# A change to a kernel

A Trainium2 kernel in raw Bass. Each change is traced through the code before it is run; then its result is given, and at the end why.

## The inputs

From the reference program:

~~~python
kernel_name = 'mk_gnn_preln_d1_gnn_r64_02fad3'
_drawn_inputs = setup_inputs
def setup_inputs(seed: int=0):
    np.random.seed(seed)
    _w = jnp.asarray
    def _rec_inputs():
        import jax
        import jax.numpy as jnp
        _gk = jax.random.key(seed)
        x = -0.000929 + 1 * jax.random.normal(jax.random.fold_in(_gk, 1), (100000, 32), jnp.float32)
        src = jax.random.randint(jax.random.fold_in(_gk, 2), (25000,), 0, 100000, jnp.int32)
        dst = jax.random.randint(jax.random.fold_in(_gk, 3), (25000,), 0, 100000, jnp.int32)
        _o = jnp.argsort(dst, stable=True)
        src = src[_o]
        dst = dst[_o]
        edge_attr_4 = 0.00086875 + 0.999764 * jax.random.normal(jax.random.fold_in(_gk, 11), (25000, 4), jnp.float32)
        edge_attr_8 = jax.random.uniform(jax.random.fold_in(_gk, 12), (25000, 8), jnp.float32, 0.0, 1)
        return (x, src, dst, edge_attr_4, edge_attr_8)
    x, src, dst, edge_attr_4, edge_attr_8 = _rec_inputs()
    def _L0_gnn_setup():
        import jax, jax.numpy as jnp
        import numpy as np
        N = 512
        E = 8192
        MUL = 8
        NB = 8
        HR = 64
        NTP = 4 * MUL * MUL
        AVG_NEI = 16.0
        INV_SQRT3 = 1.0 / np.sqrt(3.0)
        ALPHA = 1.0 / np.sqrt(2.0 * MUL)
        key = jax.random.key(seed)
        ks = jax.random.split(key, 12)
        h = jax.random.normal(ks[0], (N, 4 * MUL), jnp.float32)
        edge_index = jax.random.randint(ks[1], (2, E), 0, N)
        edge_sh = jax.random.normal(ks[2], (E, 4), jnp.float32)
        edge_radial = jax.random.uniform(ks[3], (E, NB), jnp.float32)
        def lin(k, fi, fo):
            return (jax.random.normal(k, (fi, fo), jnp.float32) / np.sqrt(fi)).astype(jnp.float32)
        W1 = lin(ks[4], NB, HR)
        b1 = jnp.zeros((HR,), jnp.float32)
        W2 = lin(ks[5], HR, HR)
        b2 = jnp.zeros((HR,), jnp.float32)
        W3 = lin(ks[6], HR, NTP)
        b3 = jnp.zeros((NTP,), jnp.float32)
        Ws = jax.random.normal(ks[7], (MUL, MUL), jnp.float32)
        Wv = jax.random.normal(ks[8], (MUL, MUL), jnp.float32)
        return dict(h=h, edge_index=edge_index, edge_sh=edge_sh, edge_radial=edge_radial, n_atoms=N, W1=W1, b1=b1, W2=W2, b2=b2, W3=W3, b3=b3, Ws=Ws, Wv=Wv)
    _L0_gnn_all = _L0_gnn_setup()
    _L0_gnn_in = {k: v for k, v in _L0_gnn_all.items() if k in ('W1', 'b1', 'W2', 'b2', 'W3', 'b3', 'Ws', 'Wv')}
    del _L0_gnn_all
    return {'x': x, 'src': src, 'dst': dst, 'edge_attr_4': edge_attr_4, 'edge_attr_8': edge_attr_8, 'L0_gnn_W1': _L0_gnn_in['W1'], 'L0_gnn_b1': _L0_gnn_in['b1'], 'L0_gnn_W2': _L0_gnn_in['W2'], 'L0_gnn_b2': _L0_gnn_in['b2'], 'L0_gnn_W3': _L0_gnn_in['W3'], 'L0_gnn_b3': _L0_gnn_in['b3'], 'L0_gnn_Ws': _L0_gnn_in['Ws'], 'L0_gnn_Wv': _L0_gnn_in['Wv']}
def setup_inputs(seed=0):
    import zlib
    import numpy as np
    out = dict(_drawn_inputs(seed))
    spreads = {'L0_gnn_b1': (0.0, 0.8), 'L0_gnn_b2': (0.0, 2.0), 'L0_gnn_b3': (0.0, 2.0)}
    factors = {'edge_attr_4': 3.787,
     'edge_attr_8': 8.0,
     'L0_gnn_W1': 4.731,
     'L0_gnn_W2': 4.337,
     'L0_gnn_W3': 3.972,
     'L0_gnn_Ws': 8.0,
     'L0_gnn_Wv': 6.018}
    for name, (base, spread) in spreads.items():
        noise = np.random.default_rng([zlib.crc32(name.encode()), seed]).standard_normal(out[name].shape)
        drawn = base * np.exp(spread * noise) if base else spread * noise
        out[name] = jnp.asarray(drawn.astype(out[name].dtype))
    for name, factor in factors.items():
        out[name] = (out[name] * factor).astype(out[name].dtype)
    return out
~~~

## The kernel

This version passes the check below. Parts that the changes do not touch are left out, as marked.

~~~python
import numpy as np
import concourse.bass as bass
from concourse import mybir
from contextlib import ExitStack
def gnn_layer(nc, x, src, dst, edge_sh, edge_radial, W1, b1, W2, b2, W3, b3, Ws, Wv, out):
    f32, bf16, i32 = mybir.dt.float32, mybir.dt.bfloat16, mybir.dt.int32
    ALU = mybir.AluOpType
    ACT = mybir.ActivationFunctionType
    X = mybir.AxisListType.X
    ds = bass.ds
    P = 128
    N, D = x.shape
    E = src.shape[0]
    MUL = Ws.shape[0]
    NB, HR = W1.shape
    NTP = W3.shape[1]
    EPS = 1e-5
    SCALE = float(1.0 / np.sqrt(2.0 * MUL) / np.sqrt(16.0))
    INV_SQRT3 = float(1.0 / np.sqrt(3.0))
    SELF = float(1.0 / np.sqrt(MUL))
    R = 16
    FULL = N // (P * R)
    CH = [(c * P * R, P, R) for c in range(FULL)]
# ... lines 24 to 28 left out
    NCH = len(CH)
    XS = 8
    DBODY = 8
    DLOOP = FULL // DBODY
    T = E // P
    TAIL = E - T * P
    UT, BT = 8, 4
    NU = T // UT
    NQ = 2 * NU + 1
    assert T + 1 == NU * UT + BT and TAIL > 0
    EARLY = NU // 2
    assert EARLY * 4 == FULL
    DR = D + 1
    BW = BT * P
    HL = (NU // 2 - 2) // 2
    NS = 4
# ... lines 45 to 50 left out
    with ctx:
        def sb(name, shape, dt=f32):
            return ctx.enter_context(nc.sbuf_tensor(name, shape, dt))
        def sem(name):
            return ctx.enter_context(nc.semaphore(name))
# ... lines 56 to 78 left out
        xin = sb("xin", [P, XS, R * D])
# ... lines 80 to 83 left out
        nsum = sb("nsum", [P, 2, R])
# ... lines 85 to 90 left out
        gc = sb("gc", [P, UT * D])
# ... lines 92 to 118 left out
        ps = ctx.enter_context(nc.psum_tensor("ps", [P, 8 * 512], f32))
        def bank(b, n=1):
            return ps[:, b * 512:(b + n) * 512]
# ... lines 122 to 139 left out
        x_loaded = [sem(f"x_loaded{i}") for i in range(XS)]
# ... lines 141 to 144 left out
        def rows(ap, c, base):
            _, p, r = CH[min(base, NCH - 1)]
            r0 = c * (P * R) if base < FULL else CH[base][0]
            return ap[ds(r0, p * r), :].rearrange("(p r) d -> p (r d)", p=p), p, r * D
        def unit_slot(odd):
            return 1 if odd else 2
        def unit_count(half, odd):
            return half + (EARLY // 2 + 1 if odd else 1)
        block = ctx.enter_context(nc.Block())
        @block.sync
        def _(sp):
            def load_src(u, slot):
                sp.dma_start(src_slot[slot][:, :], src_main[:, ds(u * UT, UT)]).then_inc(src_loaded[slot], 16)
            def load_er(u, slot):
                sp.dma_start(er[slot][:, 0:UT * NB], er_main[:, ds(u * UT * NB, UT * NB)])\
                  .then_inc(er_loaded[slot], 16)
            def load_x(c, base):
                if base >= XS:
                    sp.wait_ge(s["o_done"], c - XS + 1)
                v, p, n = rows(x_v, c, base)
                sp.dma_start(xin[0:p, base % XS, 0:n], v).then_inc(x_loaded[base % XS], 16)
            def store(c, base):
                sp.wait_ge(s["o_done"], c + 1)
                v, p, n = rows(out, c, base)
                sp.dma_start(v, oc[0:p, base % XS, 0:n]).then_inc(stored[base % XS], 16)
            lt = T - NU * UT
            for c in range(2):
# ... lines 172 to 180 left out
            for k in range(4):
# ... lines 182 to 195 left out
                for t in (2 * k, 2 * k + 1):
                    sp.dma_start(w1big[t * NB:(t + 1) * NB, t // 2, (t % 2) * HR:(t % 2 + 1) * HR], W1)\
                      .then_inc(s["w_loaded"], 16)
            load_src(EARLY + 1, 2)
            load_er(0, 0)
            load_er(1, 1)
# ... lines 202 to 207 left out
            def node_pass(i, first):
                for k in range(DBODY):
                    c = i * DBODY + k
                    base = k if first else k + DBODY
                    if base >= XS:
                        store(c - XS, base - XS)
                        load_x(c, base)
                    if k in (3, 7):
                        slot = k // 4
                        sp.wait_ge(gathered[slot], (i + 1) * 16 * UT)
                        load_src(2 * i + 2 + slot, slot)
            node_pass(0, True)
            with sp.Fori(1, DLOOP - 1) as i:
                node_pass(i, False)
            for k in range(DBODY):
                c = (DLOOP - 1) * DBODY + k
                store(c - XS, c - XS)
                load_x(c, c)
                if k == 3:
                    sp.wait_ge(gathered[0], (EARLY // 2) * 16 * UT)
                    load_src(EARLY, 0)
            for c in range(FULL, NCH):
                store(c - XS, c - XS)
                load_x(c, c)
            for c in range(NCH - XS, NCH):
                store(c, c)
            def edge_pass(v, half, odd, tiles):
# ... lines 235 to 240 left out
                if tiles == UT:
                    load_src(EARLY + 3 + v, slot)
                elif tiles:
                    sp.dma_start(src_slot[slot][:, 0:lt], src_main[:, NU * UT:T]).then_inc(src_loaded[slot], 16)
                    sp.dma_start(src_slot[slot][0:TAIL, lt:lt + 1], src[T * P:E].rearrange("(n a) -> n a", a=1))\
                      .then_inc(src_loaded[slot], 16)
            sp.wait_ge(gathered[1], (EARLY // 2) * 16 * UT)
            load_src(EARLY + 2, 1)
            edge_pass(0, 0, 0, UT)
            with sp.Fori(0, HL - 1) as i:
# ... lines 251 to 256 left out
        def _(pool):
# ... lines 258 to 261 left out
            def gather(t, slot):
                pool.indirect_dma_start(xg[slot][:, t * D:(t + 1) * D], None, x,
                                        bass.IndirectOffsetOnAxis(ap=src_slot[slot][:, t:t + 1], axis=0))\
                    .then_inc(gathered[slot], 16)
            def gather_early(i, first):
                for slot in range(2):
                    pool.wait_ge(src_loaded[slot], 16 * (i + 1))
                    if not first:
                        pool.wait_ge(s["gc_done"], 2 * i + slot - 1)
                        pool.nop(nofuse=True)
                    for t in range(UT):
                        gather(t, slot)
            gather_early(0, True)
            pool.iota(rank_w[:, :], pattern=[[1, 1]], base=(127 + 63) << 23, channel_multiplier=-(1 << 23))\
                .then_inc(s["pool_const"], 1)
            pool.iota(trash_i[:, :], pattern=[[P, BT]], base=N, channel_multiplier=1).then_inc(s["pool_const"], 1)
            pool.iota(dst_i[:, T:T + 1], pattern=[[1, 1]], base=N + (BT - 1) * P, channel_multiplier=1)\
                .then_inc(s["dst_pad"], 1)
            with pool.Fori(1, EARLY // 2) as i:
                gather_early(i, False)
            pool.wait_ge(src_loaded[0], 16 * (EARLY // 2 + 1))
            pool.wait_ge(s["gc_done"], EARLY - 1)
            for t in range(UT):
                gather(t, 0)
# ... lines 286 to 288 left out
            def scatter(q, k):
                pool.wait_ge(s["idx_done"], q + 1)
                if k != 0:
                    pool.wait_ge(s["scattered"], q * 16 * BT)
                pool.nop(nofuse=True).then_inc(s["landed"], 1)
                for a in range(BT):
                    pool.indirect_dma_start(out, bass.IndirectOffsetOnAxis(ap=idx_i[:, k % NS, a:a + 1], axis=0),
                                            sums[:, k % NS, a * DR:a * DR + D], None, compute_op=ALU.add)\
                        .then_inc(s["scattered"], 16)
            def edge_pass(v, half, odd, first, tiles):
                slot, nodd = unit_slot(1 - odd), 1 - odd
                if tiles:
                    pool.wait_ge(src_loaded[slot], 16 * unit_count(half + odd, nodd) + (16 if tiles < UT else 0))
                    pool.wait_ge(s["gc_done"], EARLY + v + 1)
                    pool.nop(nofuse=True)
                for k in range(4):
                    for t in (2 * k, 2 * k + 1):
                        if t < tiles:
                            gather(t, slot)
                    scatter(4 * v + k, k if first else k + 4)
            for k in range(XS):
                pool.wait_ge(stored[k], 16 * len(range(k, NCH, XS)))
            pool.wait_ge(s["spare_stored"], 16)
            edge_pass(0, 0, 0, True, UT)
            with pool.Fori(0, HL - 1) as i:
                edge_pass(2 * i + 1, i, 1, False, UT)
# ... lines 315 to 320 left out
        def _(act):
            def copy_xT(c, base):
                _, p, r = CH[base]
                n = r // 4 * P if base >= FULL else R * D
                act.wait_ge(s["xT_ready"], c + 1)
                if base >= 4:
                    act.wait_ge(s["xc_ready"], c - 3)
                act.activation(xTs[:, base // 2 % 2, 0:n], psXT[0][:, 0:n], ACT.Copy).then_inc(s["xT_copied"], 2)
            def relu_square(c, base):
                _, p, r = CH[base]
                n = r // 4 * P if base >= FULL else R * D
                if base % 2 == 0:
                    act.wait_ge(s["xc_ready"], c + 1)
                    src_bank = psXC[base // 2 % 2]
                else:
                    act.wait_ge(s["xT_ready"], c + 1)
                    src_bank = psXT[1]
                if base >= 2:
                    act.wait_ge(s["y_ready"], c - 1)
                q = src_bank[:, 0:n] if p == P else src_bank[:, 0:p]
                m = n if p == P else p
                act.activation(sqT[:, base % 2, 0:m], q, ACT.Square)
                act.activation(rT[:, base % 2, 0:m], q, ACT.Relu).then_inc(s["rs_done"], 1)
            def node_std(c, base):
                _, p, r = CH[base]
                act.wait_ge(s["v_ready"], c + 1)
                if base >= 2:
                    act.wait_ge(s["rstd_done"], c - 1)
                act.activation(nstd[0:p, base % 2, 0:r], psV[base % 2][0:p, 0:r], ACT.Sqrt,
                               bias=epscol[0:p, :]).then_inc(s["std_done"], 1)
            def feat_square(n, w=UT * D):
                act.wait_ge(s["gc_done"], n + 1)
                act.activation(gsq[:, 0:w], gc[:, 0:w], ACT.Square).then_inc(s["gsq_done"], 1)
            def feat_std(n, w=UT):
                act.wait_ge(s["gvar_done"], n + 1)
                act.activation(gstd[:, 0:w], gvar[:, 0:w], ACT.Sqrt, bias=epscol[:, :], scale=1.0 / D)\
                   .then_inc(s["gstd_done"], 1)
# ... lines 358 to 363 left out
            def node_step(c, base, i):
                if base < NCH and base % 2 == 0:
                    copy_xT(c, base)
                if 1 <= base <= NCH:
                    relu_square(c - 1, base - 1)
                if 2 <= base <= NCH + 1:
                    node_std(c - 2, base - 2)
                if 4 <= base < FULL:
                    n = 2 * i + base % 8 // 4 - 1
                    if base % 4 == 1:
                        feat_square(n)
                    if base % 4 == 3:
                        feat_std(n)
                if base in (FULL, FULL + 2):
                    feat_square(EARLY - 1 + (base - FULL) // 2)
                if base == FULL + 1:
                    feat_std(EARLY - 1)
            for k in range(DBODY):
                node_step(k, k, 0)
# ... lines 383 to 386 left out
            with act.Fori(1, DLOOP) as i:
                for k in range(DBODY):
                    node_step(i * DBODY + k, k + DBODY, i)
            for c in range(FULL, NCH + 2):
                node_step(c, c, DLOOP)
            def mlp_in(u, k):
                act.wait_ge(s["erT_ready"], u + 1)
                if k > 0:
                    act.wait_ge(s["l1_ready"], u)
                act.activation(erT[:, :], psER, ACT.Copy).then_inc(s["erT_copied"], 1)
            def mlp_one(u, k, w=4 * P):
                act.wait_ge(s["l1_ready"], u + 1)
                if k > 0:
                    act.wait_ge(s["l2_ready"], u)
                act.activation(x1[:, 0:w], psMLP[:, 0:w], ACT.Silu, bias=b1col[:, :]).then_inc(s["x1_done"], 1)
            def mlp_two(u, k, w=4 * P):
                act.wait_ge(s["l2_ready"], u + 1)
                if k > 1:
                    act.wait_ge(s["tp_ready"], 2 * u - 2)
                act.activation(x2[:, k % 2, 0:w], psMLP[:, 0:w], ACT.Silu, bias=b2col[:, :]).then_inc(s["x2_done"], 1)
            def copy_sums(q, k):
                act.wait_ge(s["sum_ready"], q + 1)
                if k >= NS:
                    act.wait_ge(s["landed"], q - NS + 2)
                act.activation(sums[:, k % NS, :], psSUM, ACT.Copy).then_inc(s["sums_done"], 1)
            def dst_col(q, k):
                if k >= NS:
                    act.wait_ge(s["sq_done"], q - NS + 1)
                act.activation(dcol[:, k % NS, :], dst_f[:, ds(q * BT, BT)], ACT.Copy).then_inc(s["dcol_done"], 1)
            def dst_square(q, k):
                act.wait_ge(s["dT_ready"], q + 1)
                act.wait_ge(s["dcol_done"], q + 1)
                if k >= 1:
                    act.wait_ge(s["eq_done"], q)
                for b in range(BT):
                    m = act.activation(dsq[:, b * BW:b * BW + (BT - b) * P], psDT[:, b * P:BW], ACT.Square,
                                       bias=dcol[:, k % NS, b:b + 1], scale=-1.0)
                m.then_inc(s["sq_done"], 1)
# ... lines 425 to 452 left out
            def edge_pass(v, first, last):
                n = EARLY + 1 + v
                for h in range(2):
                    u, k = 2 * v + h, (h if first else h + 4)
                    q, kq = 2 * u, 2 * k
                    end = last and h == 1
                    if h == 0:
                        feat_std(n - 1)
                    if not end:
                        mlp_in(u + 2, k + 2)
                    if not (first and h == 0):
                        copy_sums(q - 1, kq - 1)
                    dst_square(q + 1, kq + 1)
                    if not end:
                        mlp_one(u + 2, k + 2, 2 * P if last else 4 * P)
                        dst_col(q + 3, kq + 3)
                    dst_equal(q + 1, kq + 1)
                    if h == 1:
                        feat_square(n, BT * D if last else UT * D)
                    copy_sums(q, kq)
                    dst_square(q + 2, kq + 2)
                    if not end:
                        mlp_two(u + 2, k + 2, 2 * P if last else 4 * P)
                        dst_col(q + 4, kq + 4)
                    dst_equal(q + 2, kq + 2)
            edge_pass(0, True, False)
            with act.Fori(1, NU // 2 - 1) as v:
                edge_pass(v, False, False)
            edge_pass(NU // 2 - 1, False, True)
            feat_std(NU, BT)
            copy_sums(NQ - 2, NQ - 2)
            copy_sums(NQ - 1, NQ - 1)
        @block.tensor
        def _(pe):
            loop = {}
            def transposes(c, base):
                _, p, r = CH[base]
                if base % 2 == 0:
                    pe.wait_ge(x_loaded[base % XS], loaded_count(c, base))
                    rows_in = xin[0:p, base % XS, :]
                    if base >= 2:
                        pe.wait_ge(s["xT_copied"], c - 1)
                else:
                    pe.wait_ge(s["xc_done"], c + 1)
                    rows_in = xc[0:p, base // 2 % 2, :]
                    if base >= 2:
# ... lines 499 to 502 left out
                m.then_inc(s["xT_ready"], 1)
            def loaded_count(c, base):
                if isinstance(c, int):
                    return 16 * (c // XS + 1)
                return loop["i"] * (16 * DBODY // XS) + 16 * ((base - DBODY) // XS + 1)
            def centre(c, base):
                _, p, r = CH[base]
                pe.wait_ge(s["xT_copied"], c + 1)
                if base >= 4:
                    pe.wait_ge(s["rs_done"], c - 3)
                n = r // 4 * P
                pe.matmul(psXC[base // 2 % 2][:, 0:n], center[:, :], xTs[:, base // 2 % 2, 0:n], start=True, stop=True)\
                  .then_inc(s["xc_ready"], 2)
            def products(c, base):
                _, p, r = CH[base]
                pe.wait_ge(s["rs_done"], c + 1)
                if base >= 1:
# ... lines 520 to 522 left out
                for g in range(r // 4):
                    m = pe.matmul(psV[base % 2][0:p, 4 * g:4 * g + 4], sqT[:, base % 2, g * P:g * P + p], ones_g[:, :],
                                  start=True, stop=True)
                m.then_inc(s["v_ready"], 1)
                for g in range(r // 4):
                    m = pe.matmul(psY[base % 2][0:p, g * P:(g + 1) * P], rT[:, base % 2, g * P:g * P + p], wself[:, :],
                                  start=True, stop=True)
                m.then_inc(s["y_ready"], 1)
            def node_step(c, base):
                if base < NCH:
                    transposes(c, base)
                if 1 <= base <= NCH and base % 2 == 1:
                    centre(c - 1, base - 1)
                if 2 <= base <= NCH + 1:
                    if base == 2:
                        pe.wait_ge(s["selfw_placed"], 64)
                    products(c - 2, base - 2)
# ... lines 540 to 543 left out
            with pe.Fori(1, DLOOP) as i:
                loop["i"] = i
                for k in range(DBODY):
                    node_step(i * DBODY + k, k + DBODY)
            for c in range(FULL, NCH + 2):
                node_step(c, c)
            def er_turn(u, k, slot, loads):
                if slot < 2:
                    pe.wait_ge(er_loaded[slot], 16 * loads)
                else:
                    pe.wait_ge(s["erlast_loaded"], 32)
                if k > 0:
                    pe.wait_ge(s["erT_copied"], u)
                pe.transpose(psER, er[slot][:, :], ident[:, :]).then_inc(s["erT_ready"], 1)
            def layer1(u, k, pairs=4):
                pe.wait_ge(s["erT_copied"], u + 1)
                if k > 0:
                    pe.wait_ge(s["x2_done"], u)
                for j in range(pairs):
                    m = pe.matmul(psMLP[:, j * P:(j + 1) * P], w1big[:, j, :], erT[:, :], start=True, stop=True)
                m.then_inc(s["l1_ready"], 1)
            def layer2(u, k, pairs=4):
                pe.wait_ge(s["x1_done"], u + 1)
                pe.matmul(psMLP[:, 0:pairs * P], w2blk[:, :], x1[:, 0:pairs * P], start=True, stop=True)\
                  .then_inc(s["l2_ready"], 1)
            def layer3(q, k, u):
                pe.wait_ge(s["x2_done"], u + 1)
                if k >= 2:
                    pe.wait_ge(s["prod_done"], q - 1)
                for h in range(2):
                    j = 2 * (k % 2) + h
                    o = psTP[k % 2][:, h * 2 * NTP:(h + 1) * 2 * NTP]
                    pe.matmul(o, x2[:, k // 2 % 2, j * P:(j + 1) * P], w3blk[:, :], start=True, stop=False)
                    m = pe.matmul(o, ones3[:, :], b3rows[:, :], start=False, stop=True)
                m.then_inc(s["tp_ready"], 1)
            def dst_rows(q, k):
                pe.wait_ge(s["dcol_done"], q + 1)
                if k >= 1:
                    pe.wait_ge(s["sq_done"], q)
                for b in range(BT):
                    m = pe.transpose(psDT[:, b * P:(b + 1) * P], dcol[:, k % NS, b:b + 1].to_broadcast([P, P]), ident[:, :])
                m.then_inc(s["dT_ready"], 1)
            def sum_batch(q, k):
                pe.wait_ge(s["msg_done"], q + 1)
                pe.wait_ge(s["eq_done"], q + 1)
                if k >= 1:
                    pe.wait_ge(s["sums_done"], q)
                for a in range(BT):
                    for b in [a] + list(range(a)):
                        o, n = b * BW + (a - b) * P, (DR if b == a else D)
                        m = pe.matmul(psSUM[:, a * DR:a * DR + n], eq[:, k % 2, o:o + P], msg[:, k % 2, b, 0:n],
                                      start=(b == a), stop=(b == a - 1 or a == 0))
                m.then_inc(s["sum_ready"], 1)
            pe.wait_ge(s["o_done"], NCH)
            pe.wait_ge(s["w_loaded"], 16 * (2 + 8 + UT))
            pe.wait_ge(s["b3_placed"], 32)
# ... lines 600 to 607 left out
            def edge_pass(v, first, last):
                for h in range(2):
                    u, k = 2 * v + h, (h if first else h + 4)
                    q, kq = 2 * u, 2 * k
                    end = last and h == 1
                    layer3(q + 1, kq + 1, u)
                    dst_rows(q + 1, kq + 1)
                    if not end:
                        er_turn(u + 2, k + 2, 2 if last else h, v + 2)
                    if not (first and h == 0):
                        sum_batch(q - 1, kq - 1)
                    if not end:
                        layer1(u + 2, k + 2, 2 if last else 4)
                    layer3(q + 2, kq + 2, u + 1)
                    dst_rows(q + 2, kq + 2)
                    sum_batch(q, kq)
                    if not end:
                        layer2(u + 2, k + 2, 2 if last else 4)
            edge_pass(0, True, False)
            with pe.Fori(1, NU // 2 - 1) as v:
                edge_pass(v, False, False)
            edge_pass(NU // 2 - 1, False, True)
            sum_batch(NQ - 2, NQ - 2)
            sum_batch(NQ - 1, NQ - 1)
        @block.vector
        def _(dve):
            dve.memset(wself32[:, :], 0.0)
            dve.memset(wself[:, :], 0.0).then_inc(s["selfw_zero"], 1)
            for t in (er[0], er[1], er[2], w2blk, w3blk):
                dve.memset(t[:, :], 0.0)
            dve.memset(w1big[:, :, :], 0.0)
            dve.memset(lcnt[:, :, :], 0.0)
            dve.memset(sh_all[:, T * 4:T * 4 + 4], 0.0)
            dve.memset(spare0[:, :], 0.0)
            dve.memset(b3rows[:, :], 0.0).then_inc(s["zeroed"], 1)
            dve.memset(onecol[:, :], 1.0)
            dve.memset(epscol[:, :], EPS).then_inc(s["dve_const"], 1)
            dve.memset(ones_g[:, :], 0.0)
            dve.memset(center[:, :], 0.0)
            dve.memset(ones3[:, :], 0.0).then_inc(s["dve_zero"], 1)
            dve.wait_ge(s["dve_zero"], 1)
            dve.memset(ones3[0:3, :], 1.0)
            for g in range(4):
                dve.memset(ones_g[g * D:(g + 1) * D, g:g + 1], 1.0 / D)
                m = dve.memset(center[g * D:(g + 1) * D, g * D:(g + 1) * D], -1.0 / D)
            m.then_inc(s["dve_zero"], 1)
            dve.wait_ge(s["dve_zero"], 2)
            dve.wait_ge(s["pool_const"], 2)
            dve.tensor_tensor(center[:, :], center[:, :], ident[:, :], ALU.add).then_inc(s["dve_const"], 1)
            dve.wait_ge(s["selfw_loaded"], 64)
            dve.tensor_scalar(wself32[:, :], wself32[:, :], SELF, None, ALU.mult).then_inc(s["selfw_scaled"], 1)
            def scale_weights():
                dve.wait_ge(s["w_loaded"], 16 * (2 + 8 + UT))
                for w in (w3blk, b3f):
                    v = w[:, :].rearrange("p (h n) -> p h n", h=2)
                    dve.tensor_scalar(v[:, :, 0:MUL * MUL], v[:, :, 0:MUL * MUL], SCALE, None, ALU.mult)
                    dve.tensor_scalar(v[:, :, 2 * MUL * MUL:NTP], v[:, :, 2 * MUL * MUL:NTP], SCALE, None, ALU.mult)
                    m = dve.tensor_scalar(v[:, :, MUL * MUL:2 * MUL * MUL], v[:, :, MUL * MUL:2 * MUL * MUL],
                                          SCALE * INV_SQRT3, None, ALU.mult)
                    m.then_inc(s["b3_scaled"], 1)
                dve.wait_ge(s["b3_scaled"], 2)
                dve.tensor_copy(b3rows[0:1, :], b3f[:, :]).then_inc(s["b3_scaled"], 1)
                dve.wait_ge(s["b3_scaled"], 3)
                dve.tensor_tensor(b3f[:, :], b3f[:, :], b3rows[0:1, :], ALU.subtract).then_inc(s["b3_scaled"], 1)
                dve.wait_ge(s["b3_scaled"], 4)
                dve.tensor_copy(b3mid[:, :], b3f[:, :]).then_inc(s["b3_scaled"], 1)
                dve.wait_ge(s["b3_scaled"], 5)
                dve.tensor_tensor(b3r[:, :], b3f[:, :], b3mid[:, :], ALU.subtract).then_inc(s["b3_scaled"], 1)
                dve.wait_ge(s["b3_scaled"], 6)
                dve.tensor_copy(b3lo[:, :], b3r[:, :]).then_inc(s["b3_split"], 1)
            def centre_rows(c, base):
                _, p, r = CH[base]
                dve.wait_ge(x_loaded[base % XS], loaded_count(c, base))
                xr = xin[0:p, base % XS, 0:r * D].rearrange("p (r d) -> p r d", d=D)
                k = base // 2 % 2
                dve.tensor_reduce(nsum[0:p, k, 0:r], xr, X, ALU.add).then_inc(s["xsum_done"], 2)
                if base >= 4:
                    dve.wait_ge(s["xT_ready"], c - 3)
                dve.wait_ge(s["xsum_done"], c + 1)
                dve.scalar_tensor_tensor(out=xc[0:p, k, 0:r * D].rearrange("p (r d) -> p r d", d=D),
                                         in0=nsum[0:p, k, 0:r].rearrange("p (r a) -> p r a", a=1).to_broadcast([p, r, D]),
                                         scalar=-1.0 / D, in1=xr, op0=ALU.mult, op1=ALU.add).then_inc(s["xc_done"], 2)
            def loaded_count(c, base):
                if isinstance(c, int):
                    return 16 * (c // XS + 1)
                return loop["i"] * (16 * DBODY // XS) + 16 * ((base - DBODY) // XS + 1)
            def node_out(c, base):
                _, p, r = CH[base]
                dve.wait_ge(s["std_done"], c + 1)
                dve.reciprocal(nrstd[0:p, base % 2, 0:r], nstd[0:p, base % 2, 0:r]).then_inc(s["rstd_done"], 1)
                dve.wait_ge(s["y_ready"], c + 1)
                dve.wait_ge(s["rstd_done"], c + 1)
                if base >= XS:
                    dve.wait_ge(stored[base % XS], store_count(c, base))
                o = oc[0:p, base % XS, 0:r * D].rearrange("p (r d) -> p r d", d=D)
                dve.tensor_tensor(o, psY[base % 2][0:p, 0:r * D].rearrange("p (r d) -> p r d", d=D),
                                  nrstd[0:p, base % 2, 0:r].rearrange("p (r a) -> p r a", a=1).to_broadcast([p, r, D]),
                                  ALU.mult).then_inc(s["y_used"], 1)
                dve.wait_ge(s["y_used"], c + 1)
                dve.tensor_tensor(oc[0:p, base % XS, 0:r * D], oc[0:p, base % XS, 0:r * D], xin[0:p, base % XS, 0:r * D],
                                  ALU.add).then_inc(s["o_done"], 1)
            loop = {}
            def store_count(c, base):
                if isinstance(c, int):
                    return 16 * (c // XS)
                return loop["i"] * (16 * DBODY // XS) + 16 * ((base - DBODY) // XS)
            def gathered_rows(slot, w):
                return xg[slot][:, 0:w * D].rearrange("p (t d) -> p t d", d=D)
            def feat_sum(n, slot, count, w=UT):
                dve.wait_ge(gathered[slot], count)
                dve.tensor_reduce(gsum[:, 0:w], gathered_rows(slot, w), X, ALU.add).then_inc(s["gsum_done"], 1)
            def feat_centre(n, slot, w=UT):
                dve.wait_ge(s["gsum_done"], n + 1)
                dve.scalar_tensor_tensor(out=gc[:, 0:w * D].rearrange("p (t d) -> p t d", d=D),
                                         in0=gsum[:, 0:w].rearrange("p (t a) -> p t a", a=1).to_broadcast([P, w, D]),
                                         scalar=-1.0 / D, in1=gathered_rows(slot, w), op0=ALU.mult, op1=ALU.add)\
                   .then_inc(s["gc_done"], 1)
            def feat_var(n, w=UT):
                dve.wait_ge(s["gsq_done"], n + 1)
                dve.tensor_reduce(gvar[:, 0:w], gsq[:, 0:w * D].rearrange("p (t d) -> p t d", d=D), X, ALU.add)\
                   .then_inc(s["gvar_done"], 1)
            def feat_rstd(n, w=UT):
                dve.wait_ge(s["gstd_done"], n + 1)
                dve.reciprocal(grstd[:, 0:w], gstd[:, 0:w]).then_inc(s["grstd_done"], 1)
            def feat_scale(n, w=UT):
                dve.wait_ge(s["grstd_done"], n + 1)
                dve.scalar_tensor_tensor(out=h_all[:, ds(n * (UT * D), w * D)].rearrange("p (t d) -> p t d", d=D),
                                         in0=gc[:, 0:w * D].rearrange("p (t d) -> p t d", d=D), scalar=0.0,
                                         in1=grstd[:, 0:w].rearrange("p (t a) -> p t a", a=1).to_broadcast([P, w, D]),
                                         op0=ALU.max, op1=ALU.mult).then_inc(s["h_done"], 1)
            def node_step(c, base, i):
                if base % 2 == 1 and base + 2 < NCH:
                    centre_rows(c + 2, base + 2)
                n = 2 * i + base % 8 // 4 - 1
                if 8 <= base <= FULL and base % 4 == 0:
                    feat_rstd(n - 1)
                    feat_scale(n - 1)
                if 4 <= base <= FULL and base % 4 == 0:
                    feat_sum(n, (base // 4 - 1) % 2, (i + (1 if base % 8 // 4 else 0)) * (16 * UT))
                    feat_centre(n, (base // 4 - 1) % 2)
                if 4 <= base < FULL and base % 4 == 2:
                    feat_var(n)
                if base == FULL + 1:
                    feat_var(EARLY - 1)
                if base == FULL + 2:
                    feat_rstd(EARLY - 1)
                    feat_scale(EARLY - 1)
                    feat_sum(EARLY, 0, (EARLY // 2 + 1) * (16 * UT))
                    feat_centre(EARLY, 0)
                if base == FULL + 3:
                    feat_var(EARLY)
                if 2 <= base <= NCH + 1:
                    node_out(c - 2, base - 2)
            centre_rows(1, 1)
            for k in range(DBODY):
                node_step(k, k, 0)
                if k == 6:
                    scale_weights()
            dve.wait_ge(s["pool_const"], 4)
            dve.tensor_copy(trash[:, :], trash_i[:, :])
            rw = rank_w[:, :].bitcast(f32)
            dve.tensor_scalar(rank_max[:, :], rw, 2.5, None, ALU.mult)
            for k in range(2):
                for b in range(BT):
                    dve.tensor_copy(msg[:, k, b, D:DR], rw)
            dve.wait_ge(s["dst_loaded"], 32)
            dve.tensor_copy(dst_f[:, :], dst_i[:, :]).then_inc(s["dst_cast"], 1)
            dve.wait_ge(s["dst_cast"], 1)
            dve.tensor_tensor(dmt_all[:, :].rearrange("p (q t) -> p q t", t=BT),
                              dst_f[:, :].rearrange("p (q t) -> p q t", t=BT),
                              trash[:, :].rearrange("p (a t) -> p a t", a=1).to_broadcast([P, NQ, BT]), ALU.subtract)
            with dve.Fori(1, DLOOP) as i:
                loop["i"] = i
                for k in range(DBODY):
                    node_step(i * DBODY + k, k + DBODY, i)
            for c in range(FULL, NCH + 2):
                node_step(c, c, DLOOP)
            def coefs(u, k, w=UT):
                t0 = u * UT
                hs = h_all[:, ds(t0 * D, w * D)].rearrange("p (t d) -> p t d", d=D)[:, :, 0:MUL]
                hv = h_all[:, ds(t0 * D, w * D)].rearrange("p (t d) -> p t d", d=D)[:, :, MUL:D]
                sh = sh_all[:, ds(t0 * 4, w * 4)].rearrange("p (t k) -> p t k", k=4)
                c = coef[:, k % 2, 0:w, :]
                dp = dotp[:, 0:w * 24].rearrange("p (t u i) -> p t u i", u=MUL, i=3)
                dve.tensor_tensor(dp, hv.rearrange("p t (u i) -> p t u i", i=3),
                                  sh[:, :, 1:4].rearrange("p t (a i) -> p t a i", a=1).to_broadcast([P, w, MUL, 3]),
                                  ALU.mult)
                m = dve.tensor_tensor(c[:, :, 0:MUL], hs, sh[:, :, 0:1].to_broadcast([P, w, MUL]), ALU.mult)
                m.then_inc(s["dot_done"], 1)
                dve.tensor_tensor(c[:, :, 3 * MUL:6 * MUL].rearrange("p t (i u) -> p t i u", i=3),
                                  hv.rearrange("p t (u i) -> p t i u", i=3),
                                  sh[:, :, 0:1].rearrange("p t (a i) -> p t a i", a=1).to_broadcast([P, w, 3, MUL]),
                                  ALU.mult)
                dve.tensor_copy(c[:, :, 2 * MUL:3 * MUL], hs)
                dve.wait_ge(s["dot_done"], u + 1)
                dve.tensor_reduce(c[:, :, MUL:2 * MUL], dp, X, ALU.add).then_inc(s["coef_done"], 1)
            def index_rank(q, k):
                dve.wait_ge(s["sums_done"], q + 1)
                rank = sums[:, k % NS, :].rearrange("p (t d) -> p t d", d=DR)[:, :, D]
                dve.scalar_tensor_tensor(out=first[:, :], in0=rank, scalar=rank_max[:, :], in1=dmt_all[:, ds(q * BT, BT)],
                                         op0=ALU.is_lt, op1=ALU.mult).then_inc(s["first_done"], 1)
            def index_later(q, k):
                dve.wait_ge(s["eq_done"], q + 1)
                dve.wait_ge(s["first_done"], q + 1)
                dve.scalar_tensor_tensor(out=idx_f[:, :], in0=lcnt[:, k % NS, :], scalar=0.5, in1=first[:, :],
                                         op0=ALU.is_lt, op1=ALU.mult).then_inc(s["idxf_done"], 1)
            def index_out(q, k):
                dve.wait_ge(s["idxf_done"], q + 1)
                dve.tensor_tensor(idx_i[:, k % NS, :], idx_f[:, :], trash[:, :], ALU.add).then_inc(s["idx_done"], 1)
            def products(q, k, u):
                r = k % 2
# ... lines 819 to 822 left out
                dve.tensor_tensor(prod[:, :, 0:192].rearrange("p t (g w) -> p t g w", w=MUL),
                                  w[:, :, 0:192].rearrange("p t (g w) -> p t g w", w=MUL),
                                  c[:, :, 0:24].rearrange("p t (g a) -> p t g a", a=1).to_broadcast([P, BT, 24, MUL]), ALU.mult)
                for i in range(3):
                    m = dve.tensor_tensor(prod[:, :, 192 + 64 * i:256 + 64 * i].rearrange("p t (g w) -> p t g w", w=MUL),
                                          w[:, :, 192:256].rearrange("p t (g w) -> p t g w", w=MUL),
                                          c[:, :, 24 + 8 * i:32 + 8 * i].rearrange("p t (g a) -> p t g a", a=1)
                                          .to_broadcast([P, BT, MUL, MUL]), ALU.mult)
                m.then_inc(s["prod_done"], 1)
            def sum_vectors(q, k):
                dve.wait_ge(s["prod_done"], q + 1)
                dve.tensor_reduce(red[:, :, :, :], prod[:, :, 128:384].rearrange("p t (g u w) -> p t g w u", u=MUL, w=MUL),
                                  X, ALU.add).then_inc(s["red_done"], 1)
            def sum_scalars(q, k):
                if k >= 2:
                    dve.wait_ge(s["sum_ready"], q - 1)
                dve.tensor_reduce(msg[:, k % 2, :, 0:MUL], prod[:, :, 0:128].rearrange("p t (u w) -> p t w u", w=MUL),
                                  X, ALU.add)
            def outer_product(q, k):
                dve.wait_ge(s["red_done"], q + 1)
                sh1 = sh_all[:, ds(q * (BT * 4), BT * 4)].rearrange("p (t k) -> p t k", k=4)[:, :, 1:4]
                dve.tensor_tensor(outer[:, :, :].rearrange("p t (w i) -> p t w i", i=3),
                                  red[:, :, 0, :].rearrange("p t (w a) -> p t w a", a=1).to_broadcast([P, BT, MUL, 3]),
                                  sh1.rearrange("p t (a i) -> p t a i", a=1).to_broadcast([P, BT, MUL, 3]), ALU.mult)\
                   .then_inc(s["outer_done"], 1)
            def vectors(q, k):
                dve.wait_ge(s["outer_done"], q + 1)
                dve.tensor_tensor(msg[:, k % 2, :, MUL:D].rearrange("p t (w i) -> p t w i", i=3),
                                  outer[:, :, :].rearrange("p t (w i) -> p t w i", i=3),
                                  red[:, :, 1:4, :].rearrange("p t i w -> p t w i"), ALU.add).then_inc(s["msg_done"], 1)
            dve.wait_ge(s["sh_loaded"], 32)
            def edge_pass(v, half, odd, first, last):
                n = EARLY + 1 + v
                fw = BT if last else UT
                slot = unit_slot(odd)
                count = unit_count(half, odd) * (16 * UT) - (16 * (UT - BT) if last else 0)
                for h in range(2):
                    u, ku = 2 * v + h, (h if first else h + 4)
                    dve.wait_ge(s["h_done"], n - 1 + h)
                    coefs(u, ku)
                    for r in range(2):
                        q, k = 2 * u + r, 2 * ku + r
                        ready = not (first and h == 0)
                        products(q, k, u)
                        if h == 1 and r == 0:
                            feat_sum(n, slot, count, fw)
                        if ready:
                            index_rank(q - 2, k - 2)
                        sum_vectors(q, k)
                        if h == 1 and r == 0:
                            feat_centre(n, slot, fw)
                        if ready:
                            index_later(q - 2, k - 2)
# ... lines 876 to 878 left out
                        outer_product(q, k)
                        if h == 0 and r == 1:
                            feat_rstd(n - 1)
                        if h == 1 and r == 1:
                            feat_var(n, fw)
                        vectors(q, k)
                        if h == 0 and r == 1:
                            feat_scale(n - 1)
            edge_pass(0, 0, 0, True, False)
            with dve.Fori(0, HL) as i:
                edge_pass(2 * i + 1, i, 1, False, False)
                edge_pass(2 * i + 2, i + 1, 0, False, False)
            v = NU // 2 - 1
            edge_pass(v, v // 2, 1, False, True)
            feat_rstd(NU, BT)
            feat_scale(NU, BT)
            q = NQ - 1
            dve.wait_ge(s["h_done"], NU + 1)
            coefs(NU, NU, BT)
            products(q, q, NU)
# ... lines 899 to 911 left out
_INS = ["x", "src", "dst", "edge_attr_4", "edge_attr_8", "L0_gnn_W1", "L0_gnn_b1", "L0_gnn_W2", "L0_gnn_b2",
        "L0_gnn_W3", "L0_gnn_b3", "L0_gnn_Ws", "L0_gnn_Wv"]
def kernel(**inputs):
# ... lines 915 to 920 left out
    for name in _INS:
        a = _np.ascontiguousarray(inputs[name])
        arrays[f"in_{name}_dram"] = a
        args.append(nc.dram_tensor(f"in_{name}_dram", a.shape, _mybir.dt.from_np(a.dtype), kind="ExternalInput").ap())
    n, d = inputs["x"].shape
    spare = 4 * 128
    args.append(nc.dram_tensor("out_dram", (n + spare, d), _mybir.dt.float32, kind="ExternalOutput").ap())
# ... lines 928 to 931 left out
~~~

## The check

Each version is built for the chip and then run in the instruction-level simulator with its race detector on. The run must end, and the outputs must be finite and agree with the reference within bounds. A version can fail by a data race, a semaphore race, a deadlock, NaN or inf, wrong values, a read of memory that it has not written, or a refusal by the build. The simulator fills memory that was never written with NaN and refuses most reads of bytes that still belong to an earlier tile. The race detector takes semaphore waits and drains, with what follows from them, as order. Queue order serves between TensorE's matmuls and transposes, except in the row-tile case below; on another engine it does not order a compute instruction's write after an earlier compute instruction's read, whatever the distance. It also counts as data races, when nothing orders them, two engines on one PSUM bank and 32-partition quadrant, reads included; two matmuls from different row tiles of one tiling mode into one bank and quadrant; and two Pool instructions in which different Q7 cores both read or both write the same 16 partitions, the cores being counted from each operand's start partition. A wait on an engine's compute instruction covers its earlier compute instructions. Most reads of SBUF or PSUM bytes last written under another tensor's name are refused, padding included.

## Change 1, to the kernel above

~~~diff
--- before.py
+++ after.py
@@ -675,26 +675,31 @@
                 dve.tensor_tensor(b3r[:, :], b3f[:, :], b3mid[:, :], ALU.subtract).then_inc(s["b3_scaled"], 1)
                 dve.wait_ge(s["b3_scaled"], 6)
                 dve.tensor_copy(b3lo[:, :], b3r[:, :]).then_inc(s["b3_split"], 1)
+            def row_sums(c, base):
+                _, p, r = CH[base]
+                dve.wait_ge(x_loaded[base % XS], loaded_count(c, base))
+                dve.tensor_reduce(nsum[0:p, base // 2 % 2, 0:r], xin[0:p, base % XS, 0:r * D].rearrange("p (r d) -> p r d", d=D),
+                                  X, ALU.add).then_inc(s["xsum_done"], 2)
             def centre_rows(c, base):
                 _, p, r = CH[base]
-                dve.wait_ge(x_loaded[base % XS], loaded_count(c, base))
-                xr = xin[0:p, base % XS, 0:r * D].rearrange("p (r d) -> p r d", d=D)
                 k = base // 2 % 2
-                dve.tensor_reduce(nsum[0:p, k, 0:r], xr, X, ALU.add).then_inc(s["xsum_done"], 2)
                 if base >= 4:
                     dve.wait_ge(s["xT_ready"], c - 3)
                 dve.wait_ge(s["xsum_done"], c + 1)
                 dve.scalar_tensor_tensor(out=xc[0:p, k, 0:r * D].rearrange("p (r d) -> p r d", d=D),
                                          in0=nsum[0:p, k, 0:r].rearrange("p (r a) -> p r a", a=1).to_broadcast([p, r, D]),
-                                         scalar=-1.0 / D, in1=xr, op0=ALU.mult, op1=ALU.add).then_inc(s["xc_done"], 2)
+                                         scalar=-1.0 / D, in1=xin[0:p, base % XS, 0:r * D].rearrange("p (r d) -> p r d", d=D),
+                                         op0=ALU.mult, op1=ALU.add).then_inc(s["xc_done"], 2)
             def loaded_count(c, base):
                 if isinstance(c, int):
                     return 16 * (c // XS + 1)
                 return loop["i"] * (16 * DBODY // XS) + 16 * ((base - DBODY) // XS + 1)
-            def node_out(c, base):
+            def node_rstd(c, base):
                 _, p, r = CH[base]
                 dve.wait_ge(s["std_done"], c + 1)
                 dve.reciprocal(nrstd[0:p, base % 2, 0:r], nstd[0:p, base % 2, 0:r]).then_inc(s["rstd_done"], 1)
+            def node_scale(c, base):
+                _, p, r = CH[base]
                 dve.wait_ge(s["y_ready"], c + 1)
                 dve.wait_ge(s["rstd_done"], c + 1)
                 if base >= XS:
@@ -703,6 +708,8 @@
                 dve.tensor_tensor(o, psY[base % 2][0:p, 0:r * D].rearrange("p (r d) -> p r d", d=D),
                                   nrstd[0:p, base % 2, 0:r].rearrange("p (r a) -> p r a", a=1).to_broadcast([p, r, D]),
                                   ALU.mult).then_inc(s["y_used"], 1)
+            def node_add(c, base):
+                _, p, r = CH[base]
                 dve.wait_ge(s["y_used"], c + 1)
                 dve.tensor_tensor(oc[0:p, base % XS, 0:r * D], oc[0:p, base % XS, 0:r * D], xin[0:p, base % XS, 0:r * D],
                                   ALU.add).then_inc(s["o_done"], 1)
@@ -718,6 +725,8 @@
                 dve.tensor_reduce(gsum[:, 0:w], gathered_rows(slot, w), X, ALU.add).then_inc(s["gsum_done"], 1)
             def feat_centre(n, slot, w=UT):
                 dve.wait_ge(s["gsum_done"], n + 1)
+                if not isinstance(n, int) or n > 0:
+                    dve.wait_ge(s["h_done"], n)
                 dve.scalar_tensor_tensor(out=gc[:, 0:w * D].rearrange("p (t d) -> p t d", d=D),
                                          in0=gsum[:, 0:w].rearrange("p (t a) -> p t a", a=1).to_broadcast([P, w, D]),
                                          scalar=-1.0 / D, in1=gathered_rows(slot, w), op0=ALU.mult, op1=ALU.add)\
@@ -736,28 +745,39 @@
                                          in1=grstd[:, 0:w].rearrange("p (t a) -> p t a", a=1).to_broadcast([P, w, D]),
                                          op0=ALU.max, op1=ALU.mult).then_inc(s["h_done"], 1)
             def node_step(c, base, i):
-                if base % 2 == 1 and base + 2 < NCH:
-                    centre_rows(c + 2, base + 2)
                 n = 2 * i + base % 8 // 4 - 1
-                if 8 <= base <= FULL and base % 4 == 0:
+                slot, count = (base // 4 - 1) % 2, (i + (1 if base % 8 // 4 else 0)) * (16 * UT)
+                ahead = base % 2 == 1 and base + 2 < NCH
+                out_too = 2 <= base <= NCH + 1
+                centring = 4 <= base <= FULL and base % 4 == 0
+                scaling = centring and base >= 8
+                if base == FULL + 2:
+                    n, slot, count, centring, scaling = EARLY, 0, (EARLY // 2 + 1) * (16 * UT), True, True
+                if ahead:
+                    row_sums(c + 2, base + 2)
+                if scaling:
                     feat_rstd(n - 1)
+                if centring:
+                    feat_sum(n, slot, count)
+                if out_too:
+                    node_rstd(c - 2, base - 2)
+                if scaling:
                     feat_scale(n - 1)
-                if 4 <= base <= FULL and base % 4 == 0:
-                    feat_sum(n, (base // 4 - 1) % 2, (i + (1 if base % 8 // 4 else 0)) * (16 * UT))
-                    feat_centre(n, (base // 4 - 1) % 2)
-                if 4 <= base < FULL and base % 4 == 2:
+                if base % 4 == 2 and 4 <= base < FULL:
                     feat_var(n)
                 if base == FULL + 1:
                     feat_var(EARLY - 1)
-                if base == FULL + 2:
-                    feat_rstd(EARLY - 1)
-                    feat_scale(EARLY - 1)
-                    feat_sum(EARLY, 0, (EARLY // 2 + 1) * (16 * UT))
-                    feat_centre(EARLY, 0)
+                if ahead:
+                    centre_rows(c + 2, base + 2)
+                if out_too:
+                    node_scale(c - 2, base - 2)
+                if centring:
+                    feat_centre(n, slot)
                 if base == FULL + 3:
                     feat_var(EARLY)
-                if 2 <= base <= NCH + 1:
-                    node_out(c - 2, base - 2)
+                if out_too:
+                    node_add(c - 2, base - 2)
+            row_sums(1, 1)
             centre_rows(1, 1)
             for k in range(DBODY):
                 node_step(k, k, 0)
~~~

### Trace

**Step 1. The diff, hunk by hunk.**
- (a) `centre_rows` is split. `row_sums` holds the `x_loaded` wait and the reduce into `nsum` (`xsum_done` +2). `centre_rows` keeps the `xT_ready` and `xsum_done` waits and the write of `xc`.
- (b) `node_out` is split into `node_rstd` (`nrstd`, `rstd_done`), `node_scale` (reads `psY`, writes `oc`, `y_used`) and `node_add` (`oc`, `xin`, `o_done`).
- (c) `feat_centre` gains `wait_ge(s["h_done"], n)`, skipped for integer n = 0.
- (d) `node_step` is reordered: row_sums, feat_rstd(n-1), feat_sum(n), node_rstd, feat_scale(n-1), feat_var, centre_rows, node_scale, feat_centre(n), feat_var(EARLY), node_add.
- (e) `row_sums(1, 1)` is added before `centre_rows(1, 1)`.

**Step 2. Constants.** P*R = 2048, so FULL = 48 and DLOOP = 6. T = 195, NU = 24, EARLY = 12. 1696 rows remain for the tail chunks. Their list is left out; `NCH` = 50 (128x12 and 40x4) fits the `r // 4` code and is the working value.

**Step 3. nsum.** Can `row_sums` overwrite a half still being read? Odd bases 1, 3, 5, 7 use k = 0, 1, 0, 1. `row_sums(5)` is in step 3 and its half was read by `centre_rows(1)`. Between them, in step 1, `centre_rows(3)` waits `xsum_done` >= 4. The increments are 2 after row_sums(1) and 4 after row_sums(3), which was issued after `centre_rows(1)`, so the wait covers that read. Middle trip: row_sums(21) reuses the half of 17; `centre_rows(19)` waited for 20, met only by row_sums(19), issued after centre_rows(17). The read of the fresh sums waits `xsum_done` >= c + 1, which is 2 per odd chunk. Closed.

**Step 4. xin and xc.** `centre_rows` no longer waits on `x_loaded`, but `row_sums` of the same chunk did so earlier on the same queue. Could a reload intervene? `load_x(c+8)` waits `o_done` >= c + 1, the increment of `node_add(c)`, two steps after centring the chunk. The reload is ordered after all DVE reads. `xc` still waits `xT_ready` >= c - 3 against the transpose of c - 4. In the loop's last trip, i = 5, base 15 addresses chunk 49 through `CH[17]` at full shape. The bytes beyond the short load are chunk 41's, already written in that same tensor, and the load of 49 is waited for through `x_loaded[1]`; the transpose takes only its own p rows. The extent is unchanged by the split.

**Step 5. nrstd and nstd.** `node_rstd(c)` overwrites the half `node_scale(c-2)` read. `node_add(c-2)` waits `y_used` >= c - 1, exactly that scale, two steps earlier. ACT rewrites `nstd` after `rstd_done` >= c - 1, still incremented by the reciprocal. `node_scale` waits `rstd_done` >= c + 1 for its operand. These close.

**Step 6. oc and psY.** `node_scale` keeps its `stored` wait. `node_add` waits `y_used` >= c + 1 before the read-modify-write, and the store waits `o_done`. PE's reuse of `psY` has part of its waits left out in `products`. DVE's relative order for chunks stays: scale(c-2) precedes rstd(c-1), scale(c-1) and add(c-1). A wait on any of `y_used`, `rstd_done` or `o_done` therefore covers what it covered for `psY`.

**Step 7. gsum.** `feat_sum(n)` writes over what `feat_centre(n-1)` read. Does its new place, ahead of `feat_scale(n-1)`, lose the order? `feat_rstd(n-1)` is still in front and waits `gstd_done` >= n. That comes from ACT's `feat_std(n-1)` after `gvar_done` >= n, from `feat_var(n-1)` after `gsq_done` >= n, from `feat_square(n-1)` after `gc_done` >= n. The last is the increment of `feat_centre(n-1)`. Ordered.

**Step 8. gc.** Previously the wait on `gsum_done` covered `feat_scale(n-1)`, since the sum came after it. Now the sum is issued before the scale, so `gsum_done` says nothing of that read, and queue order does not serve for a write after a read. The new line `dve.wait_ge(s["h_done"], n)` must close it. `feat_scale(n-1)` is the n-th increment of `h_done`. Base 4: n = 0, no wait, no earlier reader. Base 8, i = 1: n = 1, scale(0) gives 1. Base 12, i = 3: n = 6, scale(5) gives 6. Base 48: n = 11, scale(10) gives 11. Base 50: n = 12, scale(11) gives 12. In the edge phase n = 13, scale(12) at h = 0, r = 1 gives 13 before the centre at h = 1, r = 0; the last, n = 24, has scale(23). ACT's read of `gc` is covered by the chain of step 7. Closed, and never unmeetable.

**Step 9. grstd, gstd, gvar, gsq.** `feat_rstd(n)` overwrites `grstd` read by `feat_scale(n-1)`. It waits `gstd_done` >= n + 1, which rests on `feat_var(n)`, issued after that scale. ACT's write of `gstd` for n waits `gvar_done` >= n + 1, after `feat_rstd(n-1)`. `feat_square(n)` waits `gc_done` >= n + 1, after `feat_var(n-1)`. Base 49 runs feat_var(11), base 50 scales 11, base 51 runs feat_var(12). These hold.

**Step 10. Gather slots.** Pool refills a slot after `gc_done`. `feat_centre` remains the last reader of `xg` for its unit, with `feat_sum` before it. Counts and slots are the same: at base 50 they are 0 and (6 + 1) * 128 = 896, as before.

**Step 11. Deadlock, ordinary steps.** `node_rstd(b-2)` now comes before `centre_rows(b+2)`. Does `std_done` for b - 2 need `xc` of b + 2? ACT's node_std(b-2) sits in its step b and needs PE products(b-2) in PE step b, behind transposes(b), which for odd b needs `xc_done` for b: centred at step b - 2. PE first asks for b + 2 in its step b + 2. `centre_rows(b+2)` needs the transpose of b - 2, already issued by PE. `node_scale(b-2)` needs `y_ready` from the same PE step b. No cycle.

**Step 12. Deadlock, feature chain.** `feat_centre(n)` now sits after `node_scale`. Usually `feat_square(n)` is one ACT step later. At ACT step 48 it is the same step: copy 48, relu 47, node_std(46), then `feat_square(11)` waiting `gc_done` >= 12. DVE step 48 needs `std_done` >= 47, which node_std(46) gives before that wait, and `y_ready` >= 47, whose `rs_done` came from ACT step 47. Step 49: ACT's node_std(47) precedes `feat_std(11)`; DVE does node_rstd(47), then feat_var(11). Step 50: DVE rstd(11) uses step 49's result; node_std(48) precedes ACT's feat_square(12), and feat_centre(12) follows. Step 51: feat_var(12) needs that square. All finish. The middle case, base 8, needs `gstd_done` >= 1 from ACT step 7, fed by feat_var(0) in DVE step 6.

**Step 13. Python and operands.** At base 50 `n`, `slot` and `count` are replaced before use, and `feat_var(n)` is excluded there by `base < FULL`. `isinstance` guards the comparison for loop values. `count` is also formed on steps that do not use it, from forms already used with the loop value. Operand shapes and memories are the same, and no buffer or semaphore is added.

**Step 14. Weighing.** No fault was found. The riskiest access is the write of `gc` in `feat_centre(n)` against the read in `feat_scale(n-1)`; the `h_done` wait closes it with the exact count. The remaining doubt is the partly unseen `products` and chunk list. The forecast is a pass.

Verdict before the run: it passes the check (chance of passing: 92 in 100).

### Result

The version passed the check.

## Why change 1 passed

A near version failed with a data race:

~~~text
RaceCondition: Single-core race (core 0)
WRITE(gc) without proper synchronization with prior op READ(gc) which is DVE instruction #86, but this WRITE is only synchronized with DVE instructions through #85.
Prior Instruction I-2787 : DVE TensorScalarPtr out=[dt.float32@h_all_set:R[DVE_tmp_2785][[6272, 128], [1, 256]]] in=[dt.float32@gc_set:[[256, 128], [1, 256]], 0, dt.float32@grstd_set:[[8, 128], [1, 8], [0, 32]]] op0=AluOpType.max reverse0=False op1=AluOpType.mult reverse1=False apply_transpose=False is_tensor_scalar_addr=False is_scalar_tensor_tensor=True is_tensor_tensor_scan=False negate_second_output=False  update:S[h_done]++1
[cut]
~~~

From that version to this one:

~~~diff
--- before.py
+++ after.py
@@ -726,4 +726,6 @@
             def feat_centre(n, slot, w=UT):
                 dve.wait_ge(s["gsum_done"], n + 1)
+                if not isinstance(n, int) or n > 0:
+                    dve.wait_ge(s["h_done"], n)
                 dve.scalar_tensor_tensor(out=gc[:, 0:w * D].rearrange("p (t d) -> p t d", d=D),
                                          in0=gsum[:, 0:w].rearrange("p (t a) -> p t a", a=1).to_broadcast([P, w, D]),
~~~

The weakest place is `gc`, a single buffer. `feat_scale(n-1)` reads it and `feat_centre(n)` overwrites it. The old `node_step` issued `feat_sum(n)` after `feat_scale(n-1)`, so `feat_centre`'s wait on `gsum_done` >= n + 1 also covered the read. The change issues `feat_sum(n)` before `feat_scale(n-1)`, and that cover is gone.

The line that restores the order is `dve.wait_ge(s["h_done"], n)`: `feat_scale(n-1)` makes the n-th increment. For n = 0 there is no earlier reader, and the wait is skipped.

The near version lacks only that wait. Its message names `WRITE(gc)` against `READ(gc)`, DVE instruction #86, with `op0=AluOpType.max`, inputs `gc` and `grstd`, and `update:S[h_done]++1`. That read is `feat_scale`. The write is synchronized only through #85, likely the reciprocal of `node_rstd`, issued just before the scale and covered by `node_scale`'s wait on `rstd_done`.

The deciding rule comes from the check's text: outside TensorE, queue order does not order a compute instruction's write after an earlier compute instruction's read, whatever the distance. Other moved reads keep a wait: `nsum` through `xsum_done`, `nrstd` through `y_used`, and `gsum` through the `gstd_done`, `gvar_done`, `gsq_done`, `gc_done` chain.

On a chip. No chip run of this version is shown, and a pass in the simulator leaves that open.

The trace in hindsight. The forecast was right. Step 8 decided it: it saw that the `gsum_done` wait no longer covers the `gc` read, and matched `h_done` to n at n = 1, 6, 11, 12, 13 and 24. The near version's message confirms that reading.

Step 4 is false in "two steps after centring the chunk": `centre_rows(c)` runs in step c - 2 and `node_add(c)` in step c + 2, so four steps. Its conclusion on `xin` stands.

Step 2 took `NCH` = 50 with part of the chunk list unseen, and steps 4 and 12 use it. Step 6 rested partly on left-out waits in PE's `products`. The pass settles, for the simulator, the doubts on `psY`, the chunk list and deadlock.

To carry over. When a reduce is issued ahead of the previous unit's last reader of a single buffer, check whether the wait on that reduce's semaphore was also what ordered the next overwrite. If it was, look for a wait on the reader's own increment, with its count matched at the first, middle and last unit.
